# A change to a kernel

A Trainium2 kernel in raw Bass. Each change is traced through the code before it is run; then its result is given, and at the end why.

## The inputs

From the reference program:

~~~python
kernel_name = 'mk_prb_d1_jaxref_r8_114a4e'
~~~

The reference program's inputs, by name, type and shape:

~~~text
L0_attn_x: float32 [4, 512, 256]
L0_attn_wq: float32 [256, 2048]
L0_attn_w_down: float32 [256, 128]
L0_attn_w_up: float32 [128, 4096]
L0_attn_wo: float32 [2048, 256]
L0_ffn_gate_w: float32 [8, 256]
L0_ffn_w1: float32 [8, 256, 176]
L0_ffn_w2: float32 [8, 176, 256]
L0_ffn_w3: float32 [8, 256, 176]
L0_ffn_sw1: float32 [256, 176]
L0_ffn_sw2: float32 [176, 256]
L0_ffn_sw3: float32 [256, 176]
~~~

## The kernel

This version passes the check below. Parts that the changes do not touch are left out, as marked.

~~~python
from contextlib import ExitStack
import concourse.bass as bass
import numpy as np
from concourse import mybir
B, T, D = 4, 512, 256
H, DH, DL = 16, 128, 128
E, HID, TOP_K = 8, 176, 2
ROUTED_SCALE = 2.5
ROPE_BASE = 10000.0
EPS = 1e-5
SCALE = DH ** -0.5
P = 128
KD = D // P
NT = T // P
TT = B * NT
PAIRS = H // 2
HIDDEN = (E + 1) * HID
HTILES = -(-HIDDEN // P)
FPAIRS = -(-HTILES // 2)
SLOTS = H * B
LEAD = 4
CPARTS = 3
GX = DL + E
BIG = 1e30
DX = D + 2
GROUPS = TT // 2
RTILES = (TOP_K * B * T + E * (P - 1)) // P
STILES = TT
FTILES = STILES + RTILES
F_AT = -3
GAPS = (STILES - 3, STILES - 2)
F_LAST = F_AT + FTILES - 1 + len(GAPS)
UP = 2 * HID
W13, W2C = KD * UP, 2 * D
FCOLS = W13 + W2C
PART = [slice(0, W13), slice(W13, FCOLS)]
# ... lines 37 to 40 left out
I32 = mybir.dt.int32
ALU = mybir.AluOpType
ACT = mybir.ActivationFunctionType
AX = mybir.AxisListType
WQ, WK, WUV, WO = 0, 512, 768, 1024
ATTN_COLS = 1536
W1, W3, W2 = 0, 512, 1024
FFN_COLS = 1536
PT_AT = [0, 512, 896, 1152]
PR_AT = [0, 128, 384, 768]
PROBS = 1280
def cuts(start, count, every):
    edges = [start] + [n for n in range(start + 1, start + count) if n % every == 0] + [start + count]
    return list(zip(edges, edges[1:]))
def moe_attention_kernel(nc, x_d, attn_d, ffn_d, wdown_d, gate_d, cos_d, sin_d, mask_d, ident_d,
                         iota_d, sel_d, out_d):
    with ExitStack() as ctx:
        def sb(name, shape, dt=F32):
            return ctx.enter_context(nc.sbuf_tensor(name, shape, dt))
        def ps(name, shape):
            return ctx.enter_context(nc.psum_tensor(name, shape, F32))
        def sem(name):
            return ctx.enter_context(nc.semaphore(name))
        xs_d = nc.dram_tensor("xs_sorted", (RTILES * P, DX), F32).ap()
        ys_d = nc.dram_tensor("ys_tokens", (1 + P + TT * P, D), F32).ap()
        ws_d = nc.dram_tensor("expert_parts", (E, P, 2 * FCOLS), F32).ap()
# ... lines 67 to 79 left out
        raw_f = sb("raw_f", [P, FCOLS])
# ... lines 81 to 85 left out
        wt = sb("wt", [P, 2, FCOLS], F32R)
# ... lines 87 to 110 left out
        rstd = sb("rstd", [P, 3, TT])
# ... lines 112 to 122 left out
        before = sb("before", [P, P], BF16)
# ... lines 124 to 129 left out
        share = sb("share", [P, 4])
        s_bank = [ps(f"scores{i}", [P, T]) for i in range(2)]
        pt_bank = ps("probs_t", [P, T])
        u_bank = ps("u_acc", [P, T])
        qk_bank = ps("qk_proj", [P, T])
        f_bank = ps("ffn", [P, T])
        out_bank = [ps(f"out_acc{i}", [P, 2, D]) for i in range(2)]
        ld_x, ld_const = [sem(f"ld_x{b}") for b in range(B)], sem("ld_const")
        ld_table, ld_a = sem("ld_table"), sem("ld_a")
        ld_raw, st_part = sem("ld_raw"), [sem(f"st_part{n}") for n in range(3)]
        ld_xs, st_y = [sem(f"ld_xs{i}") for i in range(2)], [sem(f"st_y{i}") for i in range(2)]
        ld_w13, ld_w2 = sem("ld_w13"), sem("ld_w2")
        st_zsum = sem("st_zsum")
        st_zero, st_rows, ld_rows = sem("st_zero"), sem("st_rows"), [sem(f"ld_rows{g}") for g in range(GROUPS)]
        st_out = sem("st_out")
        stats, var_ok, std_ok = sem("stats"), sem("var_ok"), sem("std_ok")
        inv_step = sem("inv_step")
        xn_ok, xt_ok, xhi_ok, xlo_ok = sem("xn_ok"), sem("xt_ok"), sem("xhi_ok"), sem("xlo_ok")
        wd_hi_ok, wd_lo_ok = sem("wd_hi_ok"), sem("wd_lo_ok")
        ct_ok, cthi_ok, ctlo_ok = sem("ct_ok"), sem("cthi_ok"), sem("ctlo_ok")
        c_ok, clo_ok = sem("c_ok"), sem("clo_ok")
        tanh_ok = sem("tanh_ok")
        route_step, chosen_ok, rank_ok, rcopy_ok, place_ok = (sem("route_step"), sem("chosen_ok"), sem("rank_ok"),
                                                              sem("rcopy_ok"), sem("place_ok"))
        const_ok, zero_ok = sem("const_ok"), sem("zero_ok")
        ids_ok, ids2_ok, home_ok = sem("ids_ok"), sem("ids2_ok"), sem("home_ok")
# ... lines 156 to 159 left out
        sh_hi_ok, sh_lo_ok = sem("sh_hi_ok"), sem("sh_lo_ok")
# ... lines 161 to 171 left out
        N_CONST, N_TABLE = 4, 3
# ... lines 173 to 185 left out
        def f32(ap):
            return ap.bitcast(F32)
        def need(eng, semaphore, value):
            if value > 0:
                eng.wait_ge(semaphore, value)
        def flat(ap):
            return ap.rearrange("p t e -> p (t e)")
        def exists(m):
            return 0 <= m < SLOTS
        def where(m):
            return (m // 8) % 2, (m % 8) // 2, m % 2
        def prep(s):
            q, r = s // 8 + 1, s % 8
            return (q, r) if s >= 0 and q < PAIRS else (None, None)
        def ffn_tile(s):
            return s - F_AT - sum(g < s for g in GAPS) if F_AT <= s <= F_LAST and s not in GAPS else None
        def routed(f):
            return f - STILES if f is not None and f >= STILES else None
        def pro_batch(s):
            return s + LEAD + 1 if 0 <= s + LEAD + 1 < B else None
        PICK_AT, PLACE_AT = 0, 2
        RAW_DMAS = [0]
        for e in (E, *range(E)):
            RAW_DMAS.append(RAW_DMAS[-1] + 2 * len(cuts(e * HID, HID, 2 * P)))
            RAW_DMAS.append(RAW_DMAS[-1] + sum(len(cuts(e * HID + n, m, P)) for n, m in ((0, P), (P, HID - P))))
        RAW_DMAS = RAW_DMAS[2:]
        def part_steps(s):
            return (s + 3,) if 0 <= s + 3 < 2 * E else ()
        SCATTERS = {PLACE_AT + 1 + n: 3 + (n % 5 == 4) for n in range(10)}
        def scatter_steps(s):
            n = sum(m for at, m in SCATTERS.items() if at < s)
            return range(n, n + SCATTERS.get(s, 0))
        BACK = {F_LAST + 3: (4, 5), F_LAST + 4: (6, 7), F_LAST + 5: (0, 1), F_LAST + 6: (2, 3)}
        ADDS = {57: (4,), 58: (5,), 59: (6,), 60: (7, 0), 61: (1,), 62: (2,), 63: (3,)}
        ADD_ORDER = [g for at in sorted(ADDS) for g in ADDS[at]]
        def last_head(g, s):
            return max(m for m in range(s - 1) if where(m)[1] == g // 2)
        def groups_added(b):
            return 1 + max(ADD_ORDER.index(g) for g in (2 * b, 2 * b + 1))
        def moves_rows(s):
            return s in SCATTERS
        def late(m):
            return m > F_LAST + 1
        def turn_bank(m, j):
            return f_bank if late(m) and j % 2 else pt_bank
        def back_steps(s):
            return BACK.get(s, ())
        block = ctx.enter_context(nc.Block())
        @block.sync
        def _(sp):
            def expert_up(e):
                up = raw_f[:, 0:W13].rearrange("p (k w n) -> p k w n", k=KD, w=2)
                for a, z in cuts(e * HID, HID, 2 * P):
                    for w, base in enumerate((W1, W3)):
                        src = ffn_d[a // (2 * P)][:, base:base + 2 * D].rearrange("p (k n) -> p k n", k=KD)
                        at = a % (2 * P)
                        sp.dma_start(up[:, :, w, a - e * HID:z - e * HID],
                                     src[:, :, at:at + z - a]).then_inc(ld_raw, 16)
            def expert_down(e):
                for c in range(2):
                    first, rows = e * HID + c * P, min(P, HID - c * P)
                    for a, z in cuts(first, rows, P):
                        src = ffn_d[a // (2 * P)][a % P:a % P + z - a, W2 + a // P % 2 * D:W2 + a // P % 2 * D + D]
                        sp.dma_start(raw_f[a - first:z - first, W13 + c * D:W13 + c * D + D], src).then_inc(ld_raw, 16)
            for b in range(B):
                sp.dma_start(acc[:, NT * b:NT * b + NT, :],
                             x_d[b].rearrange("(i p) d -> p i d", p=P)).then_inc(ld_x[b], 16)
# ... lines 253 to 264 left out
            def zero_rows(n):
                third = RTILES // 3
                sp.dma_start(xs_d.rearrange("(t p) d -> p t d", p=P)[:, n * third:(n + 1) * third, :],
                             zeros.unsqueeze(1).to_broadcast([P, third, DX])).then_inc(st_zero, 16)
            def zero_sums():
                sp.dma_start(ys_d[1:].rearrange("(t p) d -> p t d", p=P),
                             mask[:, 0:D].unsqueeze(1).to_broadcast([P, 1 + TT, D])).then_inc(st_zsum, 16)
            def attn_weights(q):
                sp.wait_ge(wa_hi_ok, q)
                sp.wait_ge(wa_lo_ok, q)
                sp.wait_ge(m_ok, q)
                sp.dma_start(raw_a[:, :], attn_d[q]).then_inc(ld_a, 16)
            def expert_step(n):
                if n > 0:
                    to = ws_d[(n - 1) // 2].rearrange("p (a c) -> p a c", a=2)
                    c = PART[(n - 1) % 2]
                    sp.wait_ge(part_hi_ok, n)
                    sp.dma_start(to[:, 0, c], f32(split[:, 0:c.stop - c.start])).then_inc(st_part[0], 16)
                    sp.wait_ge(part_lo_ok, n)
                    sp.dma_start(to[:, 1, c], raw_f[:, c]).then_inc(st_part[(n - 1) % 2 + 1], 16)
                if n < 2 * E:
                    if n == 0:
                        sp.wait_ge(sh_hi_ok, 1)
                        sp.wait_ge(sh_lo_ok, 1)
                    if n >= 2:
                        sp.wait_ge(st_part[n % 2 + 1], 16 * (n // 2))
                    (expert_up, expert_down)[n % 2](n // 2)
            def rows_in(t):
                if t >= RTILES:
                    return
                if t == 0:
                    sp.wait_ge(st_rows, 16 * TOP_K * TT)
                if t >= 2:
                    sp.wait_ge(fx_ok, t - 1)
                    sp.wait_ge(home_ok, t - 1)
                sp.dma_start(xs[:, t % 2, :], xs_d[t * P:(t + 1) * P, :]).then_inc(ld_xs[t % 2], 16)
            owner_reg = [None]
            def weights_in(t, part):
# ... lines 303 to 316 left out
                c = slice(0, W13) if part == 0 else slice(W13, FCOLS)
                sp.dma_start(f32(wt[:, :, c]), src[:, :, c]).then_inc((ld_w13, ld_w2)[part], 16)
            def results_in(g):
                if g == ADD_ORDER[0]:
                    for i in range(2):
                        sp.wait_ge(st_y[i], 16 * len(range(i, RTILES, 2)))
                sp.dma_start(xn[:, 2 * g:2 * g + 2, 0:D],
                             ys_d[1 + P:][2 * g * P:2 * (g + 1) * P].rearrange("(i p) d -> p i d",
                                                                               p=P)).then_inc(ld_rows[g], 16)
# ... lines 326 to 361 left out
        def _(pe):
            def product(out, pairs, start, stop, **kw):
                n = 0
                for (a_hi, a_lo), (b_hi, b_lo) in pairs:
                    for a, b in ((a_hi, b_hi), (a_hi, b_lo), (a_lo, b_hi)):
                        last = pe.matmul(out, a, b, start=start and n == 0,
                                         stop=stop and n == 3 * len(pairs) - 1, **kw)
                        n += 1
                return last
            def value_output(bank):
                for hp in range(2):
                    last = pe.matmul(bank[:, hp * D:hp * D + D], raw_a[:, WUV + hp * DL:WUV + hp * DL + DL],
                                     raw_a[:, WO + hp * D:WO + hp * D + D], start=True, stop=True)
                last.then_inc(m_ok, 1)
            def x_rows(b, k, bank):
                for i in range(NT):
                    pe.wait_ge(xn_ok, NT * b + i + 1)
                    last = pe.transpose(bank[:, i * P:i * P + P], xn[:, NT * b + i, k * P:k * P + P], ident[:, :])
                last.then_inc(xt_ok, 1)
            def x_of(b):
                return [(xn_hi[:, k, b * T:b * T + T], xn_lo[:, k, b * T:b * T + T]) for k in range(KD)]
            def latent(b, bank):
                pe.wait_ge(xlo_ok, KD * (b + 1))
                product(bank, [((wd_hi[:, k, 0:DL], wd_lo[:, k, 0:DL]), x_of(b)[k]) for k in range(KD)],
                        True, True).then_inc(ct_ok, 1)
            def latent_rows(b):
                for i in range(NT):
                    x = [(hi[:, i * P:i * P + P], lo[:, i * P:i * P + P]) for hi, lo in x_of(b)]
                    last = product(three[:, i, :] if i < 3 else rows_bank[:, 0:GX],
                                   [(x[k], (wd_hi[:, k, :], wd_lo[:, k, :])) for k in range(KD)], True, True)
                last.then_inc(c_ok, 1)
            def ranks():
                pe.wait_ge(chosen_ok, 1)
                pe.wait_ge(add_ok, 2)
                pe.matmul(rank_bank[:, 0:TT * E], before[:, :], chosen[:, :], start=True, stop=True)
                pe.matmul(rank_bank[:, TT * E:2 * TT * E], ones[:, :], chosen[:, :], start=True,
                          stop=True).then_inc(rank_ok, 1)
# ... lines 399 to 493 left out
            def bank_free(f):
                if f <= STILES:
                    need(pe, ysh_ok, f)
                else:
                    pe.wait_ge(yev_ok, f - STILES)
            def sorted_rows(f):
                t = routed(f)
                if t is None:
                    return
                bank_free(f)
                pe.wait_ge(ld_xs[t % 2], 16 * (t // 2 + 1))
                for k in range(KD):
                    last = pe.transpose(f_bank[:, k * P:k * P + P], xs[:, t % 2, k * P:k * P + P], ident[:, :])
                last.then_inc(fx_ok, 1)
            def hidden(f):
# ... lines 509 to 511 left out
                if t is None:
                    bank_free(f)
                    if f == 0:
                        pe.wait_ge(m_lo_ok, 1)
                        pe.wait_ge(sh_hi_ok, 1)
                        pe.wait_ge(sh_lo_ok, 1)
                    x = [(xn_hi[:, k, f * P:f * P + P], xn_lo[:, k, f * P:f * P + P]) for k in range(KD)]
                else:
# ... lines 520 to 524 left out
            def hidden_rows(f):
                if f is None:
                    return
                pe.wait_ge(g_ok, f + 1)
                for c in range(2):
                    last = pe.transpose(f_bank[:, c * P:c * P + P], g[:, c * P:c * P + P], ident[:, :])
                last.then_inc(gt_ok, 1)
            def expert_output(f):
                if f is None:
                    return
                t = routed(f)
                pe.wait_ge(glo_ok, f + 1)
                if t is not None:
                    pe.wait_ge(ld_w2, 16 * (t + 1))
                w = [(wt[:, 0, W13 + c * D:W13 + c * D + D], wt[:, 1, W13 + c * D:W13 + c * D + D]) for c in range(2)]
                x = [(g_hi[:, c * P:c * P + P], g_lo[:, c * P:c * P + P]) for c in range(2)]
                product(f_bank[:, 0:D], list(zip(x, w)), True, True).then_inc(y_ok, 1)
            def batch_rows(s):
                b = pro_batch(s)
                if b is None:
                    return
                pe.wait_ge(clo_ok, b)
                pe.wait_ge(tanh_ok, b)
                x_rows(b, 0, u_bank)
                x_rows(b, 1, pt_bank)
            def batch_latents(s):
                b = pro_batch(s)
                if b is None:
                    return
                pe.wait_ge(ctlo_ok, b)
                latent(b, latent_bank)
                latent_rows(b)
# ... lines 557 to 594 left out
        def _(ac):
            def m_parts(p_count, parity, bank):
                ac.wait_ge(m_ok, p_count)
                ac.activation(m_hi[:, parity, :], bank, ACT.Copy).then_inc(m_hi_ok, 1)
            def x_high(b, k, bank):
                ac.wait_ge(xt_ok, KD * b + k + 1)
                ac.activation(xn_hi[:, k, b * T:b * T + T], bank[:, :], ACT.Copy).then_inc(xhi_ok, 1)
            def latent(b, bank):
                ac.wait_ge(ct_ok, b + 1)
                ac.activation(ct_hi[:, b * T:b * T + T], bank, ACT.Copy).then_inc(cthi_ok, 1)
            def latent_rows(b):
                ac.wait_ge(c_ok, b + 1)
                t = NT * b + 3
                ac.activation(c_hi[:, NT * b:t, :], three[:, :, 0:DL], ACT.Copy)
                ac.activation(c_hi[:, t, :], rows_bank[:, 0:DL], ACT.Copy)
                ac.activation(score[:, NT * b:t, :], three[:, :, DL:GX], ACT.Tanh, scale=0.5)
                ac.activation(score[:, t, :], rows_bank[:, DL:GX], ACT.Tanh, scale=0.5).then_inc(tanh_ok, 1)
            def std_of(b):
                t = slice(NT * b, NT * b + NT)
                ac.wait_ge(var_ok, b + 1)
                ac.activation(std[:, t], rstd[:, 0, t], ACT.Sqrt).then_inc(std_ok, 1)
            std_of(0)
            ac.wait_ge(ld_const, 16 * N_CONST)
            ac.activation(wd_hi[:, :, 0:DL], wd_r, ACT.Copy).then_inc(wd_hi_ok, 1)
            ac.activation(wd_hi[:, :, DL:GX], gate_r[:, :, :], ACT.Copy).then_inc(wd_hi_ok, 1)
            for k in range(KD):
                x_high(0, k, s_bank[k])
            std_of(1)
            ac.wait_ge(ld_a, 16)
            ac.activation(wa_hi[:, 0, :], raw_a[:, 0:WUV], ACT.Copy).then_inc(wa_hi_ok, 1)
            m_parts(1, 0, f_bank[:, :])
            ac.wait_ge(zero_ok, 2)
            ac.activation(std[:, 2 * NT:TT], g[:, 0:2 * NT], ACT.Tanh)
            def batch_latents(b):
                if b is None:
                    return
                latent(b, latent_bank)
                latent_rows(b)
            def shared_parts():
                ac.wait_ge(ld_raw, 16 * RAW_DMAS[0])
                for c in PART:
                    last = ac.activation(wt[:, 0, c], raw_f[:, c], ACT.Copy)
                last.then_inc(sh_hi_ok, 1)
            def expert_parts(n):
                ac.wait_ge(ld_raw, 16 * RAW_DMAS[n + 1])
                need(ac, st_part[0], 16 * n)
                c = PART[n % 2]
                ac.activation(split[:, 0:c.stop - c.start], raw_f[:, c], ACT.Copy).then_inc(part_hi_ok, 1)
            def swap(m, which):
                if not exists(m):
                    return
                ac.wait_ge(proj_ok, 2 * m + which + 1)
                need(ac, rot_ok[which], m)
                for half in range(2):
                    last = ac.activation(swapped[64 * half:64 * half + 64, which, :],
                                         qk_bank[64 - 64 * half:128 - 64 * half, :], ACT.Copy)
                last.then_inc(swap_ok, 1)
            def rot_parts(m, which):
                if not exists(m):
                    return
                ac.wait_ge(rot_ok[which], m + 1)
                need(ac, score_ok, 4 * (m - 1))
                ac.activation(qk_hi[:, m % 2, which, :], rot[:, which, :], ACT.Copy).then_inc(rhi_ok[which], 1)
            def exps(m, i):
                if not exists(m):
# ... lines 660 to 669 left out
            def pt_parts(m, j):
                if not exists(m):
                    return
                if m > 0:
                    ac.wait_ge(w_ok, 4 * (m - 1) + j + 1)
                ac.wait_ge(pt_ok, 4 * m + j + 1)
                n = T - j * P
                ac.activation(pt_hi[:, PT_AT[j]:PT_AT[j] + n], turn_bank(m, j)[:, 0:n], ACT.Copy).then_inc(pthi_ok, 1)
            def u_parts(m):
                if not exists(m):
                    return
                need(ac, d_ok, 2 * m)
                ac.wait_ge(w_ok, 4 * (m + 1))
                ac.activation(u_hi[:, :], u_bank[:, :], ACT.Copy).then_inc(uhi_ok, 1)
            def sorted_parts(f):
                t = routed(f)
                if t is None:
                    return
                need(ac, hu_ok, f)
                ac.wait_ge(fx_ok, t + 1)
                ac.activation(xs_hi[:, :], f_bank[:, 0:D], ACT.Copy).then_inc(xshi_ok, 1)
            def tanh(f):
                if f is None:
                    return
                need(ac, gated_ok, f)
                ac.wait_ge(hu_ok, f + 1)
                ac.activation(th[:, :], f_bank[:, 0:HID], ACT.Tanh, scale=0.5).then_inc(th_ok, 1)
            def g_parts(f):
                if f is None:
                    return
                need(ac, y_ok, f)
                ac.wait_ge(gt_ok, f + 1)
                ac.activation(g_hi[:, :], f_bank[:, 0:2 * P], ACT.Copy).then_inc(ghi_ok, 1)
            def result(f):
                t = routed(f)
                if t is None:
                    return
                need(ac, st_y[t % 2], 16 * (t // 2))
                ac.wait_ge(y_ok, f + 1)
                ac.wait_ge(home_ok, t + 1)
                ac.activation(ysb[:, t % 2, :], f_bank[:, 0:D], ACT.Copy,
                              scale=share[:, t % 4:t % 4 + 1]).then_inc(yev_ok, 1)
            def weights(s):
                q, r = prep(s)
                if r == 2:
                    need(ac, proj_ok, 16 * (q - 1))
                    ac.wait_ge(ld_a, 16 * (q + 1))
                    ac.activation(wa_hi[:, q % 2, :], raw_a[:, 0:WUV], ACT.Copy).then_inc(wa_hi_ok, 1)
                if r == 3:
                    need(ac, d_ok, 16 * (q - 1))
                    m_parts(q + 1, q % 2, out_bank[0][:, :, :].rearrange("p n d -> p (n d)"))
            for s in range(-LEAD, SLOTS):
# ... lines 722 to 738 left out
                g_parts(f)
                rot_parts(s + 3, 1)
                pt_parts(s + 1, 1)
                for n in part_steps(s):
                    expert_parts(n)
                if s == -LEAD:
                    latent(b1, latent_bank)
                swap(s + 4, 0)
                if s == -LEAD:
                    shared_parts()
                    latent_rows(b1)
                if b is not None:
                    x_high(b, 0, u_bank)
                    x_high(b, 1, pt_bank)
        @block.gpsimd
        def _(pool):
            pool.memset(raw_f[:, W13 + D:FCOLS], 0.0).then_inc(zero_ok, 1)
            pool.memset(g[:, :], 0.0).then_inc(zero_ok, 1)
            pool.memset(u_lo[:, 0:DX].bitcast(U32), 0).then_inc(zero_ok, 1)
            pool.memset(scan[:, :, 0:TT + 1, :], 0.0).then_inc(const_ok, 1)
            pool.memset(tiles_of[:, :, 0:E], 0.0).then_inc(const_ok, 1)
            pool.memset(ones[:, :], 1.0).then_inc(const_ok, 1)
            pool.wait_ge(ld_const, 16 * N_CONST)
            pool.tensor_scalar(iota_e[:, :], iota[:, :], 1.0, -float(E), ALU.mult, ALU.add).then_inc(const_ok, 1)
            for n in range(2):
                pool.tensor_scalar(steps_r[:, n, :], iota[:, :], float(P), float(n * E * P), ALU.mult,
                                   ALU.add).then_inc(const_ok, 1)
            for n in range(5):
                pool.tensor_scalar(steps_t[:, n, :], iota[:, :], 1.0, float(n * E), ALU.mult,
                                   ALU.add).then_inc(const_ok, 1)
            def weights_low(q):
                pool.wait_ge(wa_hi_ok, q + 1)
                pool.tensor_tensor(wa_lo[:, q % 2, :], raw_a[:, 0:WUV], f32(wa_hi[:, q % 2, :]),
                                   ALU.subtract).then_inc(wa_lo_ok, 1)
            weights_low(0)
            pool.wait_ge(ld_table, 16 * N_TABLE)
            def shared_parts():
                pool.wait_ge(sh_hi_ok, 1)
                for c in PART:
                    last = pool.tensor_tensor(wt[:, 1, c], raw_f[:, c], f32(wt[:, 0, c]), ALU.subtract)
                last.then_inc(sh_lo_ok, 1)
            def sin_product(m, which):
                if not exists(m):
                    return
                pool.wait_ge(swap_ok, 2 * m + which + 1)
                if which == 1:
                    pool.wait_ge(rot_ok[0], m + 1)
                pool.tensor_tensor(swapped[:, which, :], swapped[:, which, :], sin_t[:, :],
                                   ALU.mult).then_inc(sinm_ok[which], 1)
            def rotate(m, which):
                if not exists(m):
                    return
                pool.wait_ge(cosm_ok[which], m + 1)
                pool.wait_ge(sinm_ok[which], m + 1)
                pool.tensor_tensor(rot[:, which, :], rot[:, which, :], swapped[:, which, :],
                                   ALU.add).then_inc(rot_ok[which], 1)
            def rot_parts(m, which):
                if not exists(m):
                    return
                pool.wait_ge(rhi_ok[which], m + 1)
                pool.tensor_tensor(qk_lo[:, m % 2, which, :], rot[:, which, :], f32(qk_hi[:, m % 2, which, :]),
                                   ALU.subtract).then_inc(rlo_ok[which], 1)
            def scatter(n):
                k, t = divmod(n, TT)
# ... lines 803 to 813 left out
            def result_home(f):
# ... lines 815 to 822 left out
                pool.indirect_dma_start(out=ys_d,
                                        out_offset=bass.IndirectOffsetOnAxis(ap=home[:, t % 4:t % 4 + 1], axis=0),
                                        in_=ysb[:, t % 2, :], in_offset=None,
                                        compute_op=ALU.add).then_inc(st_y[t % 2], 16)
            def row_homes(f):
                t = routed(f)
                if t is None:
                    return
                pool.wait_ge(ld_xs[t % 2], 16 * (t // 2 + 1))
                need(pool, st_y[t % 2], 16 * (t // 2 - 1))
                pool.tensor_copy(share[:, t % 4:t % 4 + 1], xs[:, t % 2, D + 1:DX])
                pool.tensor_scalar(home[:, t % 4:t % 4 + 1], xs[:, t % 2, D:D + 1], first_id[:, 0:1], None,
                                   ALU.max).then_inc(home_ok, 1)
            def add_routed(group, s):
                pool.wait_ge(ld_rows[group], 16)
                pool.wait_ge(add_ok, NT * (last_head(group, s) + 1))
                a = acc[:, 2 * group:2 * group + 2, :]
                pool.tensor_tensor(a, a, xn[:, 2 * group:2 * group + 2, 0:D], ALU.add).then_inc(yadd_ok, 1)
            for s in range(-LEAD, SLOTS):
                q, r = prep(s)
# ... lines 843 to 846 left out
                    for n in scatter_steps(s)[:2]:
                        scatter(n)
                else:
                    rotate(s + 3, 1)
                rot_parts(s + 3, 0)
                rot_parts(s + 3, 1)
                sin_product(s + 4, 0)
                if s == -LEAD:
                    shared_parts()
                if r == 2:
                    weights_low(q)
                for n in scatter_steps(s)[2:]:
                    scatter(n)
                result_home(ffn_tile(s - 1))
                row_homes(ffn_tile(s + 1))
                for group in ADDS.get(s, ()):
                    add_routed(group, s)
                if s == -LEAD + 1:
                    pool.tensor_scalar(before[:, :], mask[:, T - P:T], -1.0, None, ALU.is_lt).then_inc(const_ok, 1)
        @block.vector
        def _(ve):
            steps = {"route": 0, "inv": 0, "adds": 0, "shared": 0}
            def step(ins):
                steps["route"] += 1
                ins.then_inc(route_step, 1)
                ve.wait_ge(route_step, steps["route"])
            def variance(b):
                ve.wait_ge(ld_x[b], 16)
                need(ve, inv_step, b)
                for i in range(NT):
                    last = ve.bn_stats(bn[:, i, :], acc[:, NT * b + i, :])
                last.then_inc(stats, 1)
                ve.wait_ge(stats, b + 1)
                for i in range(NT):
                    last = ve.bn_aggr(mv[:, NT * b + i, :], bn[:, i, :])
                last.then_inc(inv_step, 1)
            def newton(v, r, m, out):
                step(ve.tensor_tensor(m, r, r, ALU.mult))
                step(ve.scalar_tensor_tensor(out=m, in0=m, scalar=-0.5, in1=v, op0=ALU.mult, op1=ALU.mult))
                step(ve.scalar_tensor_tensor(out=out, in0=m, scalar=1.5, in1=r, op0=ALU.add, op1=ALU.mult))
            def guarded(b):
                ve.wait_ge(inv_step, b + 1)
                t = slice(NT * b, NT * b + NT)
                ve.tensor_scalar(rstd[:, 0, t], mv[:, t, 1], EPS, None, ALU.add).then_inc(var_ok, 1)
            def inverse_std(b):
                v, r, m = (rstd[:, k, NT * b:NT * b + NT] for k in range(3))
                ve.wait_ge(std_ok, b + 1)
                step(ve.reciprocal(r, std[:, NT * b:NT * b + NT]))
                newton(v, r, m, v)
            def inverse_std_late():
                t = slice(2 * NT, TT)
                v, r, m = (rstd[:, k, t] for k in range(3))
                ve.wait_ge(inv_step, B)
                step(ve.tensor_scalar(v, mv[:, t, 1], EPS, None, ALU.add))
                step(ve.tensor_scalar(r.bitcast(I32), v.bitcast(I32), -0.5, 1597463007.0, ALU.mult, ALU.add))
                newton(v, r, m, r)
                newton(v, r, m, r)
                newton(v, r, m, v)
            def normalised(b):
                for t in range(NT * b, NT * b + NT):
                    ve.tensor_scalar(xn[:, t, 0:D], acc[:, t, :], mv[:, t, 0:1],
                                     rstd[:, 0, t:t + 1], ALU.subtract, ALU.mult).then_inc(xn_ok, 1)
            def x_low(b, k, bank):
                ve.wait_ge(xhi_ok, KD * b + k + 1)
                ve.tensor_tensor(xn_lo[:, k, b * T:b * T + T], bank[:, :],
                                 f32(xn_hi[:, k, b * T:b * T + T]), ALU.subtract).then_inc(xlo_ok, 1)
            def latent_low(b, bank):
                ve.wait_ge(cthi_ok, b + 1)
                ve.tensor_tensor(ct_lo[:, b * T:b * T + T], bank,
                                 f32(ct_hi[:, b * T:b * T + T]), ALU.subtract).then_inc(ctlo_ok, 1)
            def latent_rows(b):
                ve.wait_ge(tanh_ok, b + 1)
                t = NT * b + 3
                ve.tensor_tensor(c_lo[:, NT * b:t, :], three[:, :, 0:DL], f32(c_hi[:, NT * b:t, :]), ALU.subtract)
                ve.tensor_tensor(c_lo[:, t, :], rows_bank[:, 0:DL], f32(c_hi[:, t, :]),
                                 ALU.subtract).then_inc(clo_ok, 1)
            def m_parts(p_count, parity, bank):
                ve.wait_ge(m_hi_ok, p_count)
                ve.tensor_tensor(m_lo[:, parity, :], bank, f32(m_hi[:, parity, :]),
                                 ALU.subtract).then_inc(m_lo_ok, 1)
            variance(0)
            guarded(0)
            inverse_std(0)
            normalised(0)
            ve.wait_ge(wd_hi_ok, 2)
            ve.tensor_tensor(wd_lo[:, :, 0:DL], wd_r, f32(wd_hi[:, :, 0:DL]), ALU.subtract).then_inc(wd_lo_ok, 1)
            ve.tensor_tensor(wd_lo[:, :, DL:GX], gate_r[:, :, :], f32(wd_hi[:, :, DL:GX]),
                             ALU.subtract).then_inc(wd_lo_ok, 1)
            variance(1)
            guarded(1)
            for k in range(KD):
                x_low(0, k, s_bank[k])
            m_parts(1, 0, f_bank[:, :])
            inverse_std(1)
            normalised(1)
            variance(2)
            variance(3)
            def batch_latents(b):
                if b is None:
                    return
                latent_low(b, latent_bank)
                latent_rows(b)
            ve.wait_ge(ld_table, 16 * N_TABLE)
            def row_ids():
                below = route_m[:, 0:P]
                ve.wait_ge(const_ok, 3 + 1 + 2 + 5)
                step(ve.tensor_scalar(below, mask[:, T - P:T], -1.0, None, ALU.is_ge))
                step(ve.tensor_reduce(first_id[:, :], below, AX.X, ALU.add))
                ve.tensor_scalar(xn[:, :, D], steps_r[:, :, :].rearrange("p n e -> p (n e)"), first_id[:, 0:1],
                                 float(P), ALU.add, ALU.add).then_inc(ids_ok, 1)
            all_t = [P, TT, E]
            numbers = iota_e[:, :].unsqueeze(1).to_broadcast(all_t)
            def route_scores():
                ve.wait_ge(tanh_ok, B)
                ve.wait_ge(const_ok, 3 + 1 + 2 + 5)
                step(ve.tensor_scalar(score[:, :, :], score[:, :, :], 0.5, 0.5, ALU.mult, ALU.add))
            def route_best(k):
                of = (score, work)[k]
                step(ve.tensor_reduce(best[:, k, :], of[:, :, :], AX.X, ALU.max))
                step(ve.tensor_tensor(pick[:, k, :, :], of[:, :, :],
                                      best[:, k, :].unsqueeze(2).to_broadcast(all_t), ALU.is_equal))
                step(ve.tensor_tensor(pick[:, k, :, :], pick[:, k, :, :], numbers, ALU.mult))
            def route_pick(k):
                step(ve.tensor_reduce(best_e[:, :], pick[:, k, :, :], AX.X, ALU.min))
                step(ve.tensor_tensor(pick[:, k, :, :], numbers, best_e[:, :].unsqueeze(2).to_broadcast(all_t),
                                      ALU.is_equal))
                if k == 0:
                    step(ve.scalar_tensor_tensor(out=work[:, :, :], in0=pick[:, 0, :, :], scalar=-4.0,
                                                 in1=score[:, :, :], op0=ALU.mult, op1=ALU.add))
                else:
                    ve.tensor_tensor(chosen[:, :].rearrange("p (t e) -> p t e", e=E), pick[:, 0, :, :],
                                     pick[:, 1, :, :], ALU.add).then_inc(chosen_ok, 1)
            def route_weights():
                step(ve.tensor_tensor(tsum[:, 0, :], best[:, 0, :], best[:, 1, :], ALU.add))
                step(ve.tensor_scalar(tsum[:, 0, :], tsum[:, 0, :], 1e-20, None, ALU.add))
                step(ve.reciprocal(tsum[:, 1, :], tsum[:, 0, :]))
                for k, to in enumerate((xn[:, :, D + 1], topw[:, :])):
                    last = ve.scalar_tensor_tensor(out=to, in0=best[:, k, :], scalar=0.5 * ROUTED_SCALE,
                                                   in1=tsum[:, 1, :], op0=ALU.mult, op1=ALU.mult)
                last.then_inc(weights_ok, 1)
            def copy_ranks():
                ve.wait_ge(rank_ok, 1)
                ve.tensor_copy(ranks_of, rank_bank[:, 0:2 * TT * E]).then_inc(rcopy_ok, 1)
# ... lines 990 to 992 left out
            def place_counts():
                ve.wait_ge(rcopy_ok, 1)
                step(ve.tensor_copy(scan[:, 0, TT + 1:2 * TT, :], count[:, 0:TT - 1, :]))
                for n, d in enumerate((1, 2, 4, 8)):
                    step(ve.tensor_tensor(scan[:, (n + 1) % 2, TT:2 * TT, :], scan[:, n % 2, TT:2 * TT, :],
                                          scan[:, n % 2, TT - d:2 * TT - d, :], ALU.add))
            def place_tiles():
                step(ve.tensor_tensor(best_e[:, 0:E], scan[:, 0, 2 * TT - 1, :], count[:, TT - 1, :], ALU.add))
                ve.tensor_tensor(score[:, :, :], scan[:, 0, TT:2 * TT, :], rank, ALU.add)
                step(ve.tensor_tensor(work[:, :, :], best_e[:, 0:E].unsqueeze(1).to_broadcast(all_t),
                                      flat(steps_r[:, :, :]).unsqueeze(2).to_broadcast(all_t), ALU.is_gt))
                step(ve.tensor_reduce(tiles_of[:, 0, E:2 * E], work[:, :, :].rearrange("p t e -> p e t"), AX.X, ALU.add))
            def place_starts():
                for to, of, d in ((1, 0, 1), (2, 1, 2), (1, 2, 4)):
                    step(ve.tensor_tensor(tiles_of[:, to, E:2 * E], tiles_of[:, of, E:2 * E],
                                          tiles_of[:, of, E - d:2 * E - d], ALU.add))
                step(ve.tensor_tensor(tiles_of[:, 2, E:2 * E], ends, tiles_of[:, 0, E:2 * E], ALU.subtract))
                step(ve.scalar_tensor_tensor(out=work[:, :, :],
                                             in0=tiles_of[:, 2, E:2 * E].unsqueeze(1).to_broadcast(all_t),
                                             scalar=float(P), in1=score[:, :, :], op0=ALU.mult, op1=ALU.add))
            def place_rows():
                for k in range(TOP_K):
                    last = ve.tensor_tensor(pick[:, k, :, :], pick[:, k, :, :], work[:, :, :], ALU.mult)
                step(last)
                for k in range(TOP_K):
                    last = ve.tensor_reduce(tsum[:, k, :], pick[:, k, :, :], AX.X, ALU.add)
                step(last)
                ve.tensor_copy(place[:, :, :], tsum[:, :, :]).then_inc(place_ok, 1)
            def place_owners():
                all_o = [P, 40, E]
                step(ve.tensor_tensor(route_t, flat(steps_t[:, :, :]).unsqueeze(2).to_broadcast(all_o),
                                      ends.unsqueeze(1).to_broadcast(all_o), ALU.is_ge))
                step(ve.tensor_reduce(owner_f, route_t, AX.X, ALU.add))
                ve.tensor_scalar(owner[:, :], owner_f, float(E - 1), None, ALU.min).then_inc(place_ok, 1)
            def cos_product(m, which):
                if not exists(m):
                    return
                ve.wait_ge(swap_ok, 2 * m + which + 1)
                need(ve, rlo_ok[which], m)
                ve.tensor_tensor(rot[:, which, :], qk_bank[:, :], cos_t[:, :], ALU.mult).then_inc(cosm_ok[which], 1)
            def rotate(m, which):
                if not exists(m):
                    return
                ve.wait_ge(cosm_ok[which], m + 1)
                ve.wait_ge(sinm_ok[which], m + 1)
                ve.tensor_tensor(rot[:, which, :], rot[:, which, :], swapped[:, which, :],
                                 ALU.add).then_inc(rot_ok[which], 1)
            def row_max(m, i):
                if not exists(m):
                    return
                ve.wait_ge(score_ok, 4 * m + NT - i)
                n = (i + 1) * P
                a = s_bank[i % 2][:, 0:n]
                ve.tensor_tensor_reduce(a, a, mask[:, T - n:T], -SCALE, 3e38, ALU.add, ALU.min,
                                        nbias[:, m % 2, i:i + 1]).then_inc(max_ok, 1)
            def invert_sums(m):
                if not exists(m):
                    return
                ve.wait_ge(exp_ok, 4 * m + NT)
                ve.reciprocal(rsum[:, m % 4, :], sums[:, m % 4, :]).then_inc(rsum_ok, 1)
            def pt_parts(m, j):
                if not exists(m):
                    return
                ve.wait_ge(pthi_ok, 4 * m + j + 1)
                n = T - j * P
                c = slice(PT_AT[j], PT_AT[j] + n)
                ve.tensor_tensor(pt_lo[:, c], turn_bank(m, j)[:, 0:n], f32(pt_hi[:, c]), ALU.subtract).then_inc(ptlo_ok, 1)
            def u_parts(m):
                if not exists(m):
                    return
                if m == 0:
                    ve.wait_ge(st_zero, 16 * 3)
                ve.wait_ge(uhi_ok, m + 1)
                ve.tensor_tensor(u_lo[:, :], u_bank[:, :], f32(u_hi[:, :]), ALU.subtract).then_inc(ulo_ok, 1)
# ... lines 1067 to 1082 left out
            def expert_parts(n):
                ve.wait_ge(part_hi_ok, n + 1)
                c = PART[n % 2]
                ve.tensor_tensor(raw_f[:, c].bitcast(F32R), raw_f[:, c], f32(split[:, 0:c.stop - c.start]),
                                 ALU.subtract).then_inc(part_lo_ok, 1)
            def sorted_parts(f):
                t = routed(f)
                if t is None:
                    return
                ve.wait_ge(xshi_ok, t + 1)
                ve.tensor_tensor(xs_lo[:, :], f_bank[:, 0:D], f32(xs_hi[:, :]), ALU.subtract).then_inc(xslo_ok, 1)
            def gate_h(f):
                if f is None:
                    return
                ve.wait_ge(th_ok, f + 1)
                need(ve, g_ok, f)
                ve.scalar_tensor_tensor(out=gated[:, :], in0=th[:, :], scalar=1.0, in1=f_bank[:, 0:HID],
                                        op0=ALU.add, op1=ALU.mult).then_inc(gated_ok, 1)
            def gate_up(f):
                if f is None:
                    return
                ve.wait_ge(gated_ok, f + 1)
                need(ve, gt_ok, f)
                ve.tensor_tensor(g[:, 0:HID], gated[:, :], f_bank[:, HID:UP], ALU.mult).then_inc(g_ok, 1)
            def g_parts(f):
                if f is None:
                    return
                ve.wait_ge(ghi_ok, f + 1)
                ve.tensor_tensor(g_lo[:, :], f_bank[:, 0:2 * P], f32(g_hi[:, :]), ALU.subtract).then_inc(glo_ok, 1)
            def add_shared(f):
                if f is None or routed(f) is not None:
                    return
                ve.wait_ge(y_ok, f + 1)
                need(ve, add_ok, steps["adds"])
                a = acc[:, f, :]
                ve.scalar_tensor_tensor(out=a, in0=f_bank[:, 0:D], scalar=0.5, in1=a, op0=ALU.mult,
                                        op1=ALU.add).then_inc(ysh_ok, 1)
                steps["shared"] += 1
            for s in range(-LEAD, SLOTS + 1):
# ... lines 1122 to 1149 left out
                cos_product(s + 3, 1)
                gate_h(f)
                gate_up(f)
                row_max(s + 2, 2)
                if moves_rows(s):
                    rotate(s + 3, 1)
                pt_parts(s + 1, 0)
                if s > -LEAD:
                    batch_latents(b1)
                u_parts(s)
                if r == 3:
                    m_parts(q + 1, q % 2, out_bank[0][:, :, :].rearrange("p n d -> p (n d)"))
                if s == PICK_AT + 1:
                    copy_ranks()
                invert_sums(s + 1)
                row_max(s + 2, 1)
                g_parts(f)
                pt_parts(s + 1, 1)
                add_head(s, 0)
                cos_product(s + 4, 0)
                if s == -LEAD:
                    batch_latents(b1)
                    inverse_std_late()
                if s == PICK_AT - 1:
                    row_ids()
                if b is not None:
                    x_low(b, 0, u_bank)
                    x_low(b, 1, pt_bank)
                    if b + 1 < B:
                        normalised(b + 1)
def _pairs_of_heads(wq, w_up, wo):
    halves = np.concatenate([np.arange(0, DH, 2), np.arange(1, DH, 2)])
    blob = np.zeros((PAIRS, P, ATTN_COLS), wq.dtype)
    q = wq.reshape(KD, P, PAIRS, 2, DH)[..., halves]
    blob[:, :, WQ:WK] = q.transpose(2, 1, 0, 3, 4).reshape(PAIRS, P, -1)
    kv = w_up.reshape(DL, PAIRS, 2, 2, DH)
    blob[:, :, WK:WUV] = kv[:, :, :, 0, :][..., halves].transpose(1, 0, 2, 3).reshape(PAIRS, P, -1)
    blob[:, :, WUV:WO] = kv[:, :, :, 1, :].transpose(1, 3, 2, 0).reshape(PAIRS, P, -1)
    blob[:, :, WO:] = wo.reshape(PAIRS, 2, DH, D).transpose(0, 2, 1, 3).reshape(PAIRS, P, -1)
    return blob
def _pairs_of_hidden(w1, w3, w2, sw1, sw3, sw2):
    n = FPAIRS * 2 * P
    up = np.zeros((2, D, n), w1.dtype)
    down = np.zeros((n, D), w1.dtype)
    for e in range(E + 1):
        at = slice(e * HID, (e + 1) * HID)
        up[0, :, at], up[1, :, at], down[at] = (w1[e], w3[e], w2[e]) if e < E else (sw1, sw3, sw2)
    blob = np.zeros((FPAIRS, P, FFN_COLS), w1.dtype)
    u = up.reshape(2, KD, P, FPAIRS, 2 * P).transpose(3, 2, 0, 1, 4)
    blob[:, :, W1:W2] = u.reshape(FPAIRS, P, -1)
    blob[:, :, W2:] = down.reshape(FPAIRS, 2, P, D).transpose(0, 2, 1, 3).reshape(FPAIRS, P, -1)
    return blob
def _constants():
# ... lines 1203 to 1208 left out
    iota = np.tile(np.arange(E, dtype=np.float32), (P, 1))
# ... lines 1210 to 1212 left out
    sel = np.where(np.tile(chosen, (CPARTS, 1)), bf16_one, np.uint16(0))
# ... lines 1214 to 1216 left out
def kernel(**inputs):
# ... lines 1218 to 1220 left out
    ins = {
        "x": np.ascontiguousarray(a["L0_attn_x"]),
        "attn": _pairs_of_heads(a["L0_attn_wq"], a["L0_attn_w_up"], a["L0_attn_wo"]),
        "ffn": _pairs_of_hidden(a["L0_ffn_w1"], a["L0_ffn_w3"], a["L0_ffn_w2"],
                                a["L0_ffn_sw1"], a["L0_ffn_sw3"], a["L0_ffn_sw2"]),
        "wdown": np.ascontiguousarray(a["L0_attn_w_down"]),
# ... lines 1227 to 1230 left out
    aps = {name: nc.dram_tensor(f"in_{name}", v.shape, mybir.dt.from_np(v.dtype), kind="ExternalInput").ap()
           for name, v in ins.items()}
    out = nc.dram_tensor("out", (B, T, D), F32, kind="ExternalOutput").ap()
# ... lines 1234 to 1238 left out
~~~

## The check

Each version is built for the chip and then run in the instruction-level simulator with its race detector on. The run must end, and the outputs must be finite and agree with the reference within bounds. A version can fail by a data race, a semaphore race, a deadlock, NaN or inf, wrong values, a read of memory that it has not written, or a refusal by the build. The simulator fills memory that was never written with NaN and refuses most reads of bytes that still belong to an earlier tile.

## Change 1, to the kernel above

~~~diff
--- before.py
+++ after.py
@@ -136,6 +136,7 @@
         out_bank = [ps(f"out_acc{i}", [P, 2, D]) for i in range(2)]
         ld_x, ld_const = [sem(f"ld_x{b}") for b in range(B)], sem("ld_const")
         ld_table, ld_a = sem("ld_table"), sem("ld_a")
+        ld_up = sem("ld_up")
         ld_raw, st_part = sem("ld_raw"), [sem(f"st_part{n}") for n in range(3)]
         ld_xs, st_y = [sem(f"ld_xs{i}") for i in range(2)], [sem(f"st_y{i}") for i in range(2)]
         ld_w13, ld_w2 = sem("ld_w13"), sem("ld_w2")
@@ -143,7 +144,7 @@
         st_zero, st_rows, ld_rows = sem("st_zero"), sem("st_rows"), [sem(f"ld_rows{g}") for g in range(GROUPS)]
         st_out = sem("st_out")
         stats, var_ok, std_ok = sem("stats"), sem("var_ok"), sem("std_ok")
-        inv_step = sem("inv_step")
+        inv_step, guess_ok, newton_ok, pool_step = sem("inv_step"), sem("guess_ok"), sem("newton_ok"), sem("pool_step")
         xn_ok, xt_ok, xhi_ok, xlo_ok = sem("xn_ok"), sem("xt_ok"), sem("xhi_ok"), sem("xlo_ok")
         wd_hi_ok, wd_lo_ok = sem("wd_hi_ok"), sem("wd_lo_ok")
         ct_ok, cthi_ok, ctlo_ok = sem("ct_ok"), sem("cthi_ok"), sem("ctlo_ok")
@@ -206,7 +207,7 @@
         PICK_AT, PLACE_AT = 0, 2
         RAW_DMAS = [0]
         for e in (E, *range(E)):
-            RAW_DMAS.append(RAW_DMAS[-1] + 2 * len(cuts(e * HID, HID, 2 * P)))
+            RAW_DMAS.append(RAW_DMAS[-1] + (2 * len(cuts(e * HID, HID, 2 * P)) if e < E else 0))
             RAW_DMAS.append(RAW_DMAS[-1] + sum(len(cuts(e * HID + n, m, P)) for n, m in ((0, P), (P, HID - P))))
         RAW_DMAS = RAW_DMAS[2:]
         def part_steps(s):
@@ -240,7 +241,7 @@
                         src = ffn_d[a // (2 * P)][:, base:base + 2 * D].rearrange("p (k n) -> p k n", k=KD)
                         at = a % (2 * P)
                         sp.dma_start(up[:, :, w, a - e * HID:z - e * HID],
-                                     src[:, :, at:at + z - a]).then_inc(ld_raw, 16)
+                                     src[:, :, at:at + z - a]).then_inc(ld_raw if e < E else ld_up, 16)
             def expert_down(e):
                 for c in range(2):
                     first, rows = e * HID + c * P, min(P, HID - c * P)
@@ -284,8 +285,8 @@
                     sp.dma_start(to[:, 1, c], raw_f[:, c]).then_inc(st_part[(n - 1) % 2 + 1], 16)
                 if n < 2 * E:
                     if n == 0:
-                        sp.wait_ge(sh_hi_ok, 1)
-                        sp.wait_ge(sh_lo_ok, 1)
+                        sp.wait_ge(sh_hi_ok, 2)
+                        sp.wait_ge(sh_lo_ok, 2)
                     if n >= 2:
                         sp.wait_ge(st_part[n % 2 + 1], 16 * (n // 2))
                     (expert_up, expert_down)[n % 2](n // 2)
@@ -534,6 +535,9 @@
                     return
                 t = routed(f)
                 pe.wait_ge(glo_ok, f + 1)
+                if f == 0:
+                    pe.wait_ge(sh_hi_ok, 2)
+                    pe.wait_ge(sh_lo_ok, 2)
                 if t is not None:
                     pe.wait_ge(ld_w2, 16 * (t + 1))
                 w = [(wt[:, 0, W13 + c * D:W13 + c * D + D], wt[:, 1, W13 + c * D:W13 + c * D + D]) for c in range(2)]
@@ -630,11 +634,13 @@
                     return
                 latent(b, latent_bank)
                 latent_rows(b)
-            def shared_parts():
-                ac.wait_ge(ld_raw, 16 * RAW_DMAS[0])
-                for c in PART:
-                    last = ac.activation(wt[:, 0, c], raw_f[:, c], ACT.Copy)
-                last.then_inc(sh_hi_ok, 1)
+            def shared_parts(n):
+                if n == 0:
+                    ac.wait_ge(ld_up, 16 * 2 * len(cuts(E * HID, HID, 2 * P)))
+                else:
+                    ac.wait_ge(ld_raw, 16 * RAW_DMAS[0])
+                c = PART[n]
+                ac.activation(wt[:, 0, c], raw_f[:, c], ACT.Copy).then_inc(sh_hi_ok, 1)
             def expert_parts(n):
                 ac.wait_ge(ld_raw, 16 * RAW_DMAS[n + 1])
                 need(ac, st_part[0], 16 * n)
@@ -745,8 +751,9 @@
                     latent(b1, latent_bank)
                 swap(s + 4, 0)
                 if s == -LEAD:
-                    shared_parts()
+                    shared_parts(0)
                     latent_rows(b1)
+                    shared_parts(1)
                 if b is not None:
                     x_high(b, 0, u_bank)
                     x_high(b, 1, pt_bank)
@@ -772,11 +779,24 @@
                                    ALU.subtract).then_inc(wa_lo_ok, 1)
             weights_low(0)
             pool.wait_ge(ld_table, 16 * N_TABLE)
+            steps = {"pool": 0}
+            def step(ins):
+                steps["pool"] += 1
+                ins.then_inc(pool_step, 1)
+                pool.wait_ge(pool_step, steps["pool"])
             def shared_parts():
-                pool.wait_ge(sh_hi_ok, 1)
-                for c in PART:
-                    last = pool.tensor_tensor(wt[:, 1, c], raw_f[:, c], f32(wt[:, 0, c]), ALU.subtract)
-                last.then_inc(sh_lo_ok, 1)
+                for n, c in enumerate(PART):
+                    pool.wait_ge(sh_hi_ok, n + 1)
+                    pool.tensor_tensor(wt[:, 1, c], raw_f[:, c], f32(wt[:, 0, c]), ALU.subtract).then_inc(sh_lo_ok, 1)
+            def inverse_std():
+                v, r, m = (rstd[:, k, 2 * NT:TT] for k in range(3))
+                pool.wait_ge(guess_ok, 1)
+                for n in range(3):
+                    step(pool.tensor_tensor(m, r, r, ALU.mult))
+                    step(pool.tensor_tensor(m, m, v, ALU.mult))
+                    step(pool.tensor_scalar(m, m, -0.5, 1.5, ALU.mult, ALU.add))
+                    pool.tensor_tensor(v if n == 2 else r, m, r, ALU.mult).then_inc(newton_ok, 1)
+                    pool.wait_ge(newton_ok, n + 1)
             def sin_product(m, which):
                 if not exists(m):
                     return
@@ -853,6 +873,7 @@
                 sin_product(s + 4, 0)
                 if s == -LEAD:
                     shared_parts()
+                    inverse_std()
                 if r == 2:
                     weights_low(q)
                 for n in scatter_steps(s)[2:]:
@@ -893,15 +914,12 @@
                 ve.wait_ge(std_ok, b + 1)
                 step(ve.reciprocal(r, std[:, NT * b:NT * b + NT]))
                 newton(v, r, m, v)
-            def inverse_std_late():
+            def guess_std():
                 t = slice(2 * NT, TT)
-                v, r, m = (rstd[:, k, t] for k in range(3))
+                v, r = (rstd[:, k, t] for k in range(2))
                 ve.wait_ge(inv_step, B)
                 step(ve.tensor_scalar(v, mv[:, t, 1], EPS, None, ALU.add))
-                step(ve.tensor_scalar(r.bitcast(I32), v.bitcast(I32), -0.5, 1597463007.0, ALU.mult, ALU.add))
-                newton(v, r, m, r)
-                newton(v, r, m, r)
-                newton(v, r, m, v)
+                ve.tensor_scalar(r.bitcast(I32), v.bitcast(I32), -0.5, 1597463007.0, ALU.mult, ALU.add).then_inc(guess_ok, 1)
             def normalised(b):
                 for t in range(NT * b, NT * b + NT):
                     ve.tensor_scalar(xn[:, t, 0:D], acc[:, t, :], mv[:, t, 0:1],
@@ -940,7 +958,6 @@
             inverse_std(1)
             normalised(1)
             variance(2)
-            variance(3)
             def batch_latents(b):
                 if b is None:
                     return
@@ -1156,6 +1173,9 @@
                 pt_parts(s + 1, 0)
                 if s > -LEAD:
                     batch_latents(b1)
+                if s == 1 - LEAD:
+                    ve.wait_ge(newton_ok, 3)
+                    normalised(2)
                 u_parts(s)
                 if r == 3:
                     m_parts(q + 1, q % 2, out_bank[0][:, :, :].rearrange("p n d -> p (n d)"))
@@ -1169,14 +1189,15 @@
                 cos_product(s + 4, 0)
                 if s == -LEAD:
                     batch_latents(b1)
-                    inverse_std_late()
+                    variance(3)
+                    guess_std()
                 if s == PICK_AT - 1:
                     row_ids()
                 if b is not None:
                     x_low(b, 0, u_bank)
                     x_low(b, 1, pt_bank)
-                    if b + 1 < B:
-                        normalised(b + 1)
+                    if b == 2:
+                        normalised(3)
 def _pairs_of_heads(wq, w_up, wo):
     halves = np.concatenate([np.arange(0, DH, 2), np.arange(1, DH, 2)])
     blob = np.zeros((PAIRS, P, ATTN_COLS), wq.dtype)
~~~

### Trace

1. Hunks in order.
 - New semaphore `ld_up`.
 - New semaphores `guess_ok`, `newton_ok`, `pool_step`.
 - `RAW_DMAS` counts no up DMAs for expert E.
 - `expert_up` increments `ld_up` when e == E.
 - Sync `expert_step(0)` waits for `sh_hi_ok`, `sh_lo_ok` at 2.
 - `expert_output(0)` on PE waits for both at 2.
 - ScalarE `shared_parts(n)` is split by column part; part 1 comes after `latent_rows(b1)`.
 - Pool gets a `step` helper, two-increment `shared_parts`, and a Newton `inverse_std` on `rstd[:, 0:3, 8:16]`, called at s = -4.
 - VectorE `inverse_std_late` becomes `guess_std`; `variance(3)` moves to s = -4; `normalised(2)` moves to s = -3 behind `newton_ok` 3; `normalised(3)` stays at the end of s = -3.

2. DMA counts for the shared expert. E*HID = 1408. `cuts(1408, 176, 256)` cuts at 1536, giving two pieces; with w in (W1, W3) that makes 4 DMAs on `ld_up`, so 64. ScalarE waits `16 * 2 * len(...)` = 64, the full total, with no other user of `ld_up` printed. The Trainium skill warns that a partial count says nothing about which bytes landed; here the wait needs every increment.

3. `ld_raw`. `expert_down(8)`: c = 0 starts at 1408 = 11*128 with 128 rows, one piece; c = 1 starts at 1536 with 48 rows, one piece. The list before slicing is [0, 0, 2, ...], so `RAW_DMAS[0]` = 2 and the wait is 32. Could expert 0's DMAs fill that count? They are issued only after `sh_hi_ok` 2, which ScalarE gives after the 32 wait. Next, `RAW_DMAS[1]` = 2 + 2*1 = 4, and expert 0 issues two up DMAs: total 64, matching `expert_parts(0)`. The down DMAs of expert 0 wait first for `part_hi_ok` 1, given after the 64 wait. Later entries add the same increments on both sides; the last, n = 15, uses `RAW_DMAS[16]`, the last entry of 18 - 1 = 17 after the slice. The E calls themselves are in left-out lines.

4. Shared weights, part 0 against part 1. ScalarE writes `wt[:, 0, 0:W13]`, increments to 1; Pool waits 1, writes `wt[:, 1, 0:W13]`, increments `sh_lo_ok` to 1. `hidden(0)` still waits 1 and 1. Does it read part 1? The weight reads of `hidden` are left out; the up-projection weights occupy W13 columns, and `expert_output` prints the W13-onward reads. Part 0 is thus covered by 1, while part 1 writes hit other columns.
 `expert_output(0)` waits 2 and 2 before reading columns from W13. Later shared tiles follow on the same PE queue.

5. Can `sh_lo_ok` 1 come from the part 1 instruction? Pool cannot start it before `sh_hi_ok` 2, and each core handles its share of part 0 before part 1, so the part 0 completion comes first. ScalarE is strict FIFO. Both counts are sound.

6. Reuse of `raw_f`. Sync overwrites part 0 in `expert_up(0)` after both semaphores reach 2, hence after the reads of both parts by ScalarE and Pool. Part 1 is overwritten later on the same sync queue. The zeros in rows 48 to 127 of the second down chunk come from the Pool memset; ScalarE passed `ac.wait_ge(zero_ok, 2)` in its prologue. Closed.

7. The guess. `variance(3)` on VectorE waits `ld_x[3]` and `inv_step` 3, which `variance(2)` gives, so `bn` is free. It waits `stats` 4, then makes `inv_step` 4. `guess_std` waits `inv_step` 4, writes v through `step` (waited), then writes r with `guess_ok`. The increment on r implies that v is complete and read. The Python route counter counts only issued steps, so removing the Newton calls leaves its waits exact.

8. Pool Newton, trip n = 0: after `guess_ok` 1, m = r*r (`pool_step` 1), m = m*v (2), m = -0.5m + 1.5 (3), r = m*r, `newton_ok` 1 waited. Trip 1 ends with `pool_step` 6 and `newton_ok` 2. Trip 2 reaches 9, then writes v and gives `newton_ok` 3. The arithmetic equals the removed form (m*-0.5*v + 1.5)*r, with three rounds and the last into v. Every dependent pair has a wait, which the Trainium skill asks of same-engine reads on VectorE and of cross-core reads on GpSimd. Operands are all SBUF fp32, so Pool is allowed. `std[:, 8:16]`, the Tanh dummy output, is not touched.

9. Readers of the result. `normalised(2)` reads `rstd[:, 0, 8:12]` after `newton_ok` 3; `normalised(3)` follows in the same queue, reading 12:16. `mv` was covered by the `inv_step` 4 wait. Does `add_shared` change `acc[8:16]` before? Its first such tile, f = 8, is at s = 5 or later. `xn_ok` still counts tiles 0-7, 8-11, 12-15 in that order.

10. Deadlock at s = -4. Pool waits for `swap_ok` 1, `sh_hi_ok` 2, then `guess_ok`. ScalarE does `swap(0, 0)`, part 0, `latent_rows`, part 1; `latent_rows` waits `c_ok`, whose PE work needs x and down-projection parts, not `sh_*`. VectorE reaches `guess_std` after `cos_product(0, 0)`, `batch_latents` and `variance(3)`; these need ScalarE and DMAs, nothing that Pool issues after `inverse_std`. Lines at the loop heads are left out.

11. Deadlock at s = -3. `batch_rows(-3)` has b = 2 and waits `clo_ok` 2, then `xn_ok` 9 to 12. VectorE gives `clo_ok` 2 in `batch_latents`, immediately before waiting `newton_ok` 3. So PE could not start these transposes before that point anyway, and `normalised(2)` comes before `g_parts(0)` and `x_low(2, ...)`, which may need later PE work. Does anything before `normalised(2)` need it? `gate_h(0)` needs `hidden(0)`, which needs `sh_lo_ok` 1, given by Pool before it waits for `guess_ok`. Pool's Newton needs only VectorE work from s = -4. No cycle. `normalised(3)` keeps its earlier place.

12. Space and names. No buffer is added, only four semaphores; the printed declarations stay well under the 256 that the Trainium skill gives. `step` and `steps` in Pool are local to that function, and `inverse_std` there binds its own v, r, m.

13. Weighing: every new read has a waited producer and all totals agree. The riskiest new access is VectorE's read of `rstd[:, 0, 8:12]` written by Pool, closed by `ve.wait_ge(newton_ok, 3)`; next is `expert_output(0)` on part 1, closed by its two waits at 2. The remaining risk sits in left-out lines. The forecast is a pass.

Verdict before the run: it passes the check (chance of passing: 91 in 100).

### Result

The version passed the check.

## Why change 1 passed

A near version failed with a semaphore race:

~~~text
SemaphoreRace: Activation (I-7855) waits for semaphore $107 ld_raw >= 64, which can be met by SP (I-65) (incremented it to 16), SP (I-66) (incremented it to 32), SP (I-67) (incremented it to 48), SP (I-68) (incremented it to 64) and also by SP (I-67) (incremented it to 48), SP (I-68) (incremented it to 64), SP (I-69) (incremented it to 80), SP (I-70) (incremented it to 96): on hardware the wait may pass after either.
~~~

From that version to this one (the hunks that bear on the fault; 7 others are left out):

~~~diff
--- before.py
+++ after.py
@@ -137,4 +137,5 @@
         ld_x, ld_const = [sem(f"ld_x{b}") for b in range(B)], sem("ld_const")
         ld_table, ld_a = sem("ld_table"), sem("ld_a")
+        ld_up = sem("ld_up")
         ld_raw, st_part = sem("ld_raw"), [sem(f"st_part{n}") for n in range(3)]
         ld_xs, st_y = [sem(f"ld_xs{i}") for i in range(2)], [sem(f"st_y{i}") for i in range(2)]
@@ -207,7 +208,7 @@
         RAW_DMAS = [0]
         for e in (E, *range(E)):
-            RAW_DMAS.append(RAW_DMAS[-1] + 2 * len(cuts(e * HID, HID, 2 * P)))
+            RAW_DMAS.append(RAW_DMAS[-1] + (2 * len(cuts(e * HID, HID, 2 * P)) if e < E else 0))
             RAW_DMAS.append(RAW_DMAS[-1] + sum(len(cuts(e * HID + n, m, P)) for n, m in ((0, P), (P, HID - P))))
-        UP_DMAS, RAW_DMAS = RAW_DMAS[1], RAW_DMAS[2:]
+        RAW_DMAS = RAW_DMAS[2:]
         def part_steps(s):
             return (s + 3,) if 0 <= s + 3 < 2 * E else ()
@@ -241,5 +242,5 @@
                         at = a % (2 * P)
                         sp.dma_start(up[:, :, w, a - e * HID:z - e * HID],
-                                     src[:, :, at:at + z - a]).then_inc(ld_raw, 16)
+                                     src[:, :, at:at + z - a]).then_inc(ld_raw if e < E else ld_up, 16)
             def expert_down(e):
                 for c in range(2):
@@ -635,5 +636,8 @@
                 latent_rows(b)
             def shared_parts(n):
-                ac.wait_ge(ld_raw, 16 * (UP_DMAS, RAW_DMAS[0])[n])
+                if n == 0:
+                    ac.wait_ge(ld_up, 16 * 2 * len(cuts(E * HID, HID, 2 * P)))
+                else:
+                    ac.wait_ge(ld_raw, 16 * RAW_DMAS[0])
                 c = PART[n]
                 ac.activation(wt[:, 0, c], raw_f[:, c], ACT.Copy).then_inc(sh_hi_ok, 1)
~~~

The easiest place to break was ScalarE's early read of the shared expert's up weights, while the two down DMAs may still be in flight. In the near version both groups incremented `ld_raw`, and part 0 waited for `16 * UP_DMAS` = 64. The message says this wait can be met by I-65 to I-68, or by I-67 to I-70 reaching 96. The six are likely the four up DMAs and two down DMAs.

This version sends the up DMAs to their own semaphore: `.then_inc(ld_raw if e < E else ld_up, 16)`. ScalarE then waits for `16 * 2 * len(cuts(E * HID, HID, 2 * P))` = 64, everything that `ld_up` receives. `RAW_DMAS` no longer counts those four, so the part 1 wait is 32, from two down DMAs. Expert 0's DMAs cannot fill it, since sync first waits for `sh_hi_ok` and `sh_lo_ok` at 2.

The rule behind the message: a wait must not be satisfiable by an increment it did not count, unless that increment is ordered after the wait or after the increments that the wait counted. The Trainium skill gives the chip reason: in-flight DMAs sharing a semaphore can fill a count before one has landed.

The Newton chain holds because every dependent Pool step is waited and VectorE reads behind `ve.wait_ge(newton_ok, 3)`.

The trace in hindsight. The forecast was right. Steps 2 and 3 decide it: separate counts, and no later `ld_raw` DMA before `sh_hi_ok` reaches 2. Step 3's "18 - 1 = 17" is terse but right: the list holds 1 + 18 = 19 entries, and `[2:]` drops the leading 0 and one of the 18, which leaves 17; index 16 is the last. Step 11's "immediately before waiting newton_ok 3" and step 10's ordering rest on the values of `b1`, set in left-out lines; step 4 rests partly on `hidden`, left out. Step 2 did not say that the old shared `ld_raw` was what made an early wait unsafe. The pass settles the deadlock doubts of steps 10 and 11 for the simulator only; a chip run is not run.

To carry over. When a wait is moved earlier to cover only the first of several DMAs sharing a semaphore, check whether later DMAs already in flight could supply its count; here a semaphore for the up group closed that.
